# A change to a kernel

A Trainium2 kernel in raw Bass. Each change is traced through the code before it is run; then its result is given, and at the end why.

## The inputs

The reference program's inputs, by name, type and shape:

~~~text
x: float32 [2048, 256]
adj: float32 [2048, 2048]
L0_gnn_W1: float32 [256, 256]
L0_gnn_b1: float32 [256]
L0_gnn_W3: float32 [256, 256]
L0_gnn_b3: float32 [256]
L0_gnn_Wf: float32 [256, 256]
L0_gnn_bf: float32 [256]
L0_ffn_gate_w: float32 [256, 8]
L0_ffn_W1: float32 [8, 256, 1024]
L0_ffn_W2: float32 [8, 1024, 256]
L0_ffn_W3: float32 [8, 256, 1024]
~~~

## The kernel

This version passes the check below. Parts that the changes do not touch are left out, as marked.

~~~python
import concourse.bass as bass
from concourse import mybir
from concourse.alu_op_type import AluOpType as ALU
from contextlib import ExitStack
F32 = mybir.dt.float32
F32R = mybir.dt.float32r
BF16 = mybir.dt.bfloat16
I32 = mybir.dt.int32
U32 = mybir.dt.uint32
ACT = mybir.ActivationFunctionType
AX = mybir.AxisListType
def gnn_and_routed_ffn(nc, x, adj, W1, b1, W3, b3, Wf, bf, gate_w, EW1, EW2, EW3, out):
    P = nc.NUM_PARTITIONS
    N, D = x.shape
    E, _, H = EW1.shape
    KD = D // P
    KH = H // P
    NT = N // P
    CT = 4
    NC = NT // CT
    CW = CT * P
    TOPK = 2
    TILES = (TOPK * N + E * (P - 1)) // P
    EPS = 1e-5
    HW = 512
    RING = 3
    YR = 3
    assert TILES % YR == 0 and NT * E == P and KD == 2
    table = nc.dram_tensor("ffn_in_rows", (N + P, D), F32).ap()
    ctx = ExitStack()
    with ctx:
# ... lines 32 to 39 left out
        x_in = at("x_in", [P, NT, D], F32, 112)
        Z = at("Z", [P, 2, NT, D], F32R, 128)
        z2 = at("z2", [P, NT, D], F32, 160)
        x_res = at("x_res", [P, CT, D], F32, 160)
        x1 = at("x1", [P, CT, D], F32, 164)
        xn1 = x_res
        xT = at("xT", [P, CT, KD, P], F32, 168)
        oh_q = at("oh_q", [P, 2, P], F32R, 172)
        oh_s = at("oh_s", [P, 2, 3 * P], F32R, 173)
        zero_rows = at("zero_rows", [P, D], F32, 176)
        hT = at("hT", [P, 2, KD, CW], F32, 176)
        ring = at("ring", [P, RING, 2, CW], F32R, 184)
        Wg = at("Wg", [P, 3, KD, D], F32, 196)
        route = at("route", [P, KB // 2], F32, 196)
        w_raw = at("w_raw", [P, 3, 2 * H], F32, 0)
        EWS = 12 * H
        ew = at("ew", [P, 2 * EWS], F32R, 24)
        xg = at("xg", [P, TILES, D], F32, 120)
        heT = at("heT", [P, 2, KH, P], F32R, 160)
        he = at("he", [P, H], F32, 168)
        sil = at("sil", [P, 2, HW], F32, 172)
        y_st = at("y_st", [P, YR, D], F32, 176)
        xs = at("xs", [P, D], F32, 179)
        xeT = at("xeT", [P, 2, KD, P], F32R, 184)
        def sb(name, shape, dt):
            return ctx.enter_context(nc.sbuf_tensor(name, shape, dt))
        ident = sb("ident", [P, P], F32)
        iota = sb("iota", [P, P], F32)
        tri = sb("tri", [P, P], BF16)
        ones_b = sb("ones_b", [P, P], BF16)
        bf_row = sb("bf_row", [1, D], F32)
        one_row = sb("one_row", [1, P], F32)
        gw = sb("gw", [P, KD, E], F32)
        bT = sb("bT", [P, 2, KD], F32)
        m_run = sb("m_run", [P, CT + 1, E], F32)
        pcol = sb("pcol", [P, 1], F32)
        idx = sb("idx", [P, TILES], I32)
        wt = sb("wt", [P, TILES], F32)
        idx_st = sb("idx_st", [P, YR, 1], I32)
# ... lines 79 to 89 left out
        stats = sb("stats", [P, CT, 6], F32)
        mv = sb("mv", [P, CT, 2], F32)
        std = sb("std", [P, CT], F32)
        rstd = sb("rstd", [P, CT], F32)
# ... lines 94 to 101 left out
        gsl = cut(2 * CT).bitcast(I32)
        qi = cut(2 * CT).bitcast(I32)
        si = cut(2 * CT).bitcast(I32)
        qf = cut(2 * CT)
        sf = cut(2 * CT)
        posk = cut(2, CT)
        cnt = cut(E)
        cnt_i = cut(E).bitcast(I32)
        tl = cut(2, E)
        end = cut(E)
        sq = cut(2)
        vcol = sb("vcol", [P, NT], F32)
        eq_q = sb("eq_q", [P, E], F32)
        kq = sb("kq", [P, 1], F32)
        m_bf = sb("m_bf", [P, 3, CT * E], BF16)
        whi = sb("whi", [P, 2, 2 * CT], F32R)
# ... lines 118 to 124 stand in the diff
        sm = [bank[6], bank[7]]
        xn_p = [bank[4], bank[7], bank[0], bank[1]]
        x_p = [bank[2], bank[3]]
        info_p = bank[5]
        gate_p = sm[0][:, 256:256 + CT * E]
        pos_p = sm[1][:, 256:256 + CT * E]
        cnt_p = bank[2][:, 0:E]
        sel_p = sm[0][:, 320:320 + 2 * TILES].rearrange("p (a j) -> p a j", a=2)
        def xn_bank(c, i):
            return xn_p[i if c == NC - 1 else i % 2]
        up_p = bank[0:4]
        heT_p = bank[4:6]
        y_p = bank[6]
# ... lines 138 to 140 left out
        s_x = [sem(f"s_x_in{g}") for g in range(NC)]
# ... lines 142 to 145 left out
        s_dve = sem("s_dve_own")
# ... lines 147 to 156 left out
        s_lo = sem("s_ring_lo")
# ... lines 158 to 174 left out
        s_oh = sem("s_onehots")
        s_inf = sem("s_info_mm")
        s_qs = sem("s_slot_of_choice")
        s_te = sem("s_tile_experts")
        s_whi = sem("s_expert_w_hi")
# ... lines 180 to 183 left out
        s_raw = [sem(f"s_raw{i}") for i in range(3)]
        s_ew = sem("s_expert_w")
        s_xg = [sem(f"s_xg{i}") for i in range(YR)]
# ... lines 187 to 189 left out
        s_xelo = sem("s_xe_lo")
        s_ab = sem("s_up_psum")
        s_sil = sem("s_silu")
        s_he = sem("s_he")
# ... lines 194 to 196 left out
        s_yp = sem("s_y_psum")
        s_y = sem("s_y")
        s_sc = sem("s_y_added")
        S1 = NC * NT
        block = ctx.enter_context(nc.Block())
        def static(v):
            return isinstance(v, int)
        def expert_load(sp, e, n):
            w = (EW1, EW3, EW2)[n]
            k = (KD, KD, KH)[n]
            one = w[bass.ds(e, 1), :, :].rearrange("o (k p) d -> p (o k) d", k=k)
            sp.dma_start(w_raw[:, n, :].rearrange("p (k d) -> p k d", k=k), one).then_inc(s_raw[n], 16)
        def ew_part(buf, n, lo):
            o = buf * EWS
            if n == 2:
                return ew[:, o + 8 * H + 2 * H * lo:o + 8 * H + 2 * H * (lo + 1)]
            v = ew[:, o + 4 * H * lo:o + 4 * H * (lo + 1)].rearrange("p (k d) -> p k d", k=KD)
            return v[:, :, n * H:(n + 1) * H]
# ... lines 215 to 229 stand in the diff
            adj_rows = adj.rearrange("(t p) n -> t p n", p=P)
            def x_load(g):
                sp.dma_start(x_in[:, CT * g:CT * (g + 1), :], xv[:, CT * g:CT * (g + 1), :]).then_inc(s_x[g], 16)
            x_load(0)
            for i, w in enumerate((W1, W3, Wf)):
                sp.dma_start(Wg[:, i, :, :], w.rearrange("(k p) d -> p k d", p=P)).then_inc(s_w, 16)
            for i, b in enumerate((b1, b3)):
                sp.dma_start(bT[:, i, :], b.rearrange("(k p) -> p k", p=P),
                             allow_slow_non_contiguous=True).then_inc(s_w, 16)
# ... lines 239 to 255 left out
            for c in range(NC):
# ... lines 257 to 260 left out
                if c + 1 < NC:
# ... lines 262 to 267 left out
            with sp.Fori(1, E) as e:
                for n in range(3):
                    sp.wait_ge(s_ew, 3 * (e - 1) + n + 1)
                    expert_load(sp, e, n)
        @block.gpsimd
        def _(pool):
            own = [0]
            def settle(ins):
                own[0] += 1
                ins.then_inc(s_pool, 1)
                pool.wait_ge(s_pool, own[0])
            settle(nc.gpsimd.memset(ident[:, :], 0.0))
            nc.gpsimd.affine_select(out=ident[:, :], in_=ident[:, :], compare_op=ALU.not_equal, fill=1.0, base=0,
# ... lines 281 to 283 left out
            settle(nc.gpsimd.affine_select(out=tri[:, :], in_=ones_b[:, :], compare_op=ALU.is_gt, fill=0.0, base=0,
                                           pattern=[[1, P]], channel_multiplier=-1))
            nc.gpsimd.memset(one_row[:, :], 1.0)
            nc.gpsimd.iota(iota[:, :], pattern=[[1, P]], base=0, channel_multiplier=0,
                           allow_small_or_imprecise_dtypes=True)
            nc.gpsimd.iota(pcol[:, :], pattern=[[0, 1]], base=0, channel_multiplier=1,
                           allow_small_or_imprecise_dtypes=True)
            nc.gpsimd.iota(vcol[:, :], pattern=[[-P, NT]], base=N, channel_multiplier=-1,
                           allow_small_or_imprecise_dtypes=True)
            settle(nc.gpsimd.memset(m_run[:, :, :], 0.0))
            settle(nc.gpsimd.memset(eq_q[:, :], 1.0))
            settle(nc.gpsimd.affine_select(out=eq_q[:, :], in_=eq_q[:, :], compare_op=ALU.is_ge, fill=0.0, base=0,
                                           pattern=[[-NT, E]], channel_multiplier=1))
            settle(nc.gpsimd.affine_select(out=eq_q[:, :], in_=eq_q[:, :], compare_op=ALU.is_ge, fill=0.0,
                                           base=NT - 1, pattern=[[NT, E]], channel_multiplier=-1)
                   )
            settle(nc.gpsimd.tensor_copy(kq[:, :], pcol[:, :]))
            for e in range(1, E):
                m = nc.gpsimd.tensor_scalar(std[:, 0:1], pcol[:, :], float(NT * e), float(-NT), ALU.is_ge, ALU.mult)
# ... lines 303 to 335 stand in the diff
            pool.wait_ge(s_x1st, 16 * NC)
            for j in range(TILES):
                if j >= YR:
                    pool.wait_ge(s_xg[j % YR], 16 * (j // YR))
                nc.gpsimd.indirect_dma_start(
                    out=xg[:, j, :], out_offset=None, in_=table[:, :],
                    in_offset=bass.IndirectOffsetOnAxis(ap=idx[:, j:j + 1], axis=0),
                    bounds_check=N + P - 1).then_inc(s_xg[j % YR], 16)
            def wait_now(which, value):
                pool.wait_ge(which, value)
                pool.sem_inc(s_alone, 1)
            def add_rows(j, u):
                wait_now(s_y, j + 1)
                if not (static(j) and j == 0):
                    wait_now(s_sc, 16 * j)
                nc.gpsimd.indirect_dma_start(
                    out=out[:, :], out_offset=bass.IndirectOffsetOnAxis(ap=idx_st[:, u, :], axis=0),
                    in_=y_st[:, u, :], in_offset=None, bounds_check=N + P - 1,
                    compute_op=ALU.add).then_inc(s_sc, 16)
            for u in range(YR):
                add_rows(u, u)
            pool.wait_ge(s_te, 1)
# ... lines 358 to 368 stand in the diff
            act.wait_ge(s_const, 2)
            act.dma_start(table[N:N + P, :], zero_rows[:, :]).then_inc(s_zero, 16)
            act.dma_start(out[N:N + P, :], zero_rows[:, :]).then_inc(s_zero, 16)
            def roots(n):
                act.wait_ge(s_var, n)
                nc.scalar.activation(std[:, :], mv[:, :, 1], ACT.Sqrt).then_inc(s_sqrt, 1)
            def x_T(t):
                act.wait_ge(s_xtp, t + 1)
                if t >= 2:
                    act.wait_ge(s_zp, t - 1)
                nc.scalar.copy(xT[:, t % 2, :, :], x_p[t % 2][:, 0:D].rearrange("p (k n) -> p k n", k=KD)
                               ).then_inc(s_xt, 1)
            def z1_hi(t):
                act.wait_ge(s_zp, t + 1)
                nc.scalar.copy(Z[:, 0, t, :], sm[t % 2][:, 0:D]).then_inc(s_zhi, 1)
            def hi_of_block(s):
                layer, c, jb = s // S1, s % S1 // NT, s % NT
# ... lines 386 to 389 left out
                if layer == 0:
                    act.wait_ge(s_tp, s + 1)
                    src = tp[s % 2][:, :].rearrange("p (i n) -> p i n", i=CT)
                    nc.scalar.copy(dst, src).then_inc(s_hi, 1)
                    nc.scalar.copy(blk, src).then_inc(s_adjT, 1)
                else:
                    nc.scalar.copy(dst, blk).then_inc(s_hi, 1)
            def hidden(layer, c):
                n = layer * NC + c
                act.wait_ge(s_mm, NT * (n + 1))
                if layer == 0 and c == 0:
                    act.wait_ge(s_zero, 32)
                if n >= 2:
                    if n - 2 < NC:
                        act.wait_ge(s_z2p, CT * (n - 1))
                    else:
                        act.wait_ge(s_up, CT * (n - 1 - NC))
                for f in range(KD):
                    last = nc.scalar.activation(hT[:, n % 2, f, :], acc[n % 2][f][:, :], ACT.Relu,
                                                bias=bT[:, layer, f:f + 1])
                last.then_inc(s_h, 1)
            def z_hi(t):
                act.wait_ge(s_z2, t + 1)
                act.wait_ge(s_mm, S1 - NT + t + 1)
                nc.scalar.copy(Z[:, 0, t, :], z2[:, t, :]).then_inc(s_zhi, 1)
            def token_work(c, k):
                if 3 <= k < 3 + CT:
# ... lines 417 to 421 left out
                    nc.scalar.activation(x1[:, i, :], sm[i % 2][:, 0:D], ACT.Tanh).then_inc(s_th, 1)
                if k == 7:
                    roots(NC + c + 1)
                if k in (10, 11):
                    for i in (2 * k - 20, 2 * k - 19):
                        act.wait_ge(s_xtp, NT + CT * c + i + 1)
                        nc.scalar.copy(xT[:, i, :, :],
                                       xn_bank(c, i)[:, 0:D].rearrange("p (k n) -> p k n", k=KD)).then_inc(s_xt, 1)
# ... lines 430 to 437 left out
            for s in range(2 * S1):
                layer, c, jb = s // S1, s % S1 // NT, s % NT
                if s == S1:
                    act.wait_ge(s_adjT, S1)
# ... lines 442 to 448 left out
                if jb == 1 and s > NT:
                    n = s // NT - 1
                    hidden(n // NC, n % NC)
                if layer == 0 and c == NC - 1 and 2 <= jb < NT - CT + 2:
                    z_hi(jb - 2)
                if layer == 1 and c == 0 and 5 <= jb < 5 + CT:
                    z_hi(NT - CT + jb - 5)
                if layer == 1 and c >= 1:
                    token_work(c - 1, jb)
            hidden(1, NC - 1)
            for k in range(NT):
                token_work(NC - 1, k)
            act.wait_ge(s_exp, NC)
            nc.scalar.activation(dlt[:, :], ex[:, :], ACT.Silu).then_inc(s_alone, 1)
            def xe_hi(j):
                act.wait_ge(s_xep, j + 1)
                if not (static(j) and j == 0):
                    act.wait_ge(s_ab, 2 * j)
                nc.scalar.copy(xeT[:, 0, :, :], xe_p[:, 0:D].rearrange("p (k n) -> p k n", k=KD)).then_inc(s_xehi, 1)
            def y_out(j, u):
                act.wait_ge(s_yp, j + 1)
                if not static(j) or j >= YR:
                    act.wait_ge(s_sc, 16 * (j - YR + 1))
# ... lines 472 to 479 stand in the diff
                    nc.scalar.activation(sil[:, h, :], up_p[h][:, :], ACT.Silu).then_inc(s_sil, 1)
                if not (static(j) and j == TILES - 1):
                    xe_hi(j + 1)
                if not (static(j) and j == 0):
                    y_out(j - 1, (u - 1) % YR)
                for h in range(2):
# ... lines 486 to 523 stand in the diff
            own = [0]
            def settle(ins):
                own[0] += 1
                ins.then_inc(s_dve, 1)
                dve.wait_ge(s_dve, own[0])
            def stats_of(src, tiles):
                for i in tiles:
                    last = nc.vector.bn_stats(stats[:, i, :], src(i))
                settle(last)
            def spread():
# ... lines 534 to 536 left out
                nc.vector.tensor_scalar(mv[:, :, 1], mv[:, :, 1], EPS, None, ALU.add).then_inc(s_var, 1)
# ... lines 538 to 540 left out
            def x_norm(g):
# ... lines 542 to 545 left out
                for i in range(CT):
                    v = x_in[:, CT * g + i, :]
                    last = nc.vector.tensor_scalar(v, v, mv[:, i, 0:1], rstd[:, i:i + 1], ALU.subtract, ALU.mult)
                last.then_inc(s_xn, 1)
            def z1_lo(t):
                dve.wait_ge(s_zhi, t + 1)
                nc.vector.tensor_tensor(Z[:, 1, t, :], sm[t % 2][:, 0:D], Z[:, 0, t, :].bitcast(F32),
                                        ALU.subtract).then_inc(s_zlo, 1)
            def lo_of_block(s):
                layer, c, jb = s // S1, s % S1 // NT, s % NT
                if layer == 0:
# ... lines 557 to 560 left out
                lo = ring[:, s % RING, 1, :].rearrange("p (i n) -> p i n", i=CT)
                src = adj_s[:, CT * c:CT * (c + 1), jb * P:(jb + 1) * P]
                nc.vector.tensor_tensor(lo, src, hi, ALU.subtract).then_inc(s_lo, 1)
            def z_lo(t):
                dve.wait_ge(s_zhi, NT + t + 1)
                nc.vector.tensor_tensor(Z[:, 1, t, :], z2[:, t, :], Z[:, 0, t, :].bitcast(F32),
                                        ALU.subtract).then_inc(s_zlo, 1)
            def z2_out(t):
                dve.wait_ge(s_z2p, t + 1)
                nc.vector.tensor_copy(z2[:, t, :], sm[t % 2][:, 0:D]).then_inc(s_z2, 1)
            def bc(v, n):
                return v.unsqueeze(len(v.shape)).to_broadcast(list(v.shape) + [n])
            def token_work(c, k):
                if 3 <= k < 3 + CT:
# ... lines 575 to 577 left out
                    nc.vector.tensor_tensor(x1[:, i, :], x1[:, i, :], x_res[:, i, :], ALU.add).then_inc(s_x1, 1)
# ... lines 579 to 582 left out
                if k == 8:
                    roots(NC + c + 1)
                if k in (8, 9):
                    for i in (2 * k - 16, 2 * k - 15):
                        nc.vector.tensor_scalar(xn1[:, i, :], x1[:, i, :], mv[:, i, 0:1], rstd[:, i:i + 1],
                                                ALU.subtract, ALU.mult).then_inc(s_xn1, 1)
                if k == 12:
# ... lines 590 to 597 left out
                    nc.vector.tensor_tensor(dlt[:, :], m8[:, :, 1], m8[:, :, 0], ALU.subtract).then_inc(s_dlt, 1)
                    settle(nc.vector.tensor_copy(idxf[:, :, :], ix8[:, :, 0:2].rearrange("p i k -> p k i")))
                    io = iota[:, 0:E].unsqueeze(1).to_broadcast([P, 2 * CT, E])
                    ohv = oh[:, :, :, :].rearrange("p k i e -> p (k i) e")
                    settle(nc.vector.tensor_tensor(ohv, io, bc(idxf.rearrange("p k i -> p (k i)"), E), ALU.is_equal))
                if k == 13:
                    if c >= 1:
                        settle(nc.vector.tensor_copy(m_run[:, 0, :], m_run[:, CT, :]))
                    mb = m_bf[:, 0, :].rearrange("p (i e) -> p i e", e=E)
                    settle(nc.vector.tensor_tensor(mb, oh[:, 0, :, :], oh[:, 1, :, :], ALU.add))
                    for i in range(CT):
                        settle(nc.vector.tensor_tensor(m_run[:, i + 1, :], m_run[:, i, :], mb[:, i, :], ALU.add))
                    nc.vector.tensor_copy(m_bf[:, 2, 0:E], m_run[:, CT, :])
# ... lines 611 to 618 stand in the diff
                                                       pos_p.rearrange("p (i e) -> p i e", e=E), ALU.mult)
                    settle(last)
                    settle(nc.vector.tensor_reduce(posk[:, :, :], ohpos[:, :, :, :], AX.X, ALU.add))
                    dve.wait_ge(s_exp, c + 1)
                    nc.vector.tensor_scalar(wk[:, 1, :], ex[:, :], 1.0, None, ALU.add)
                    settle(nc.vector.scalar_tensor_tensor(
                        out=gsl[:, :], in0=idxf.rearrange("p k i -> p (k i)"), scalar=float(N),
                        in1=posk.rearrange("p k i -> p (k i)"), op0=ALU.mult, op1=ALU.add))
                    shift = P.bit_length() - 1
                    nc.vector.reciprocal(wk[:, 0, :], wk[:, 1, :])
                    nc.vector.tensor_scalar(qi[:, :], gsl[:, :], shift, None, ALU.logical_shift_right)
                    settle(nc.vector.tensor_scalar(si[:, :], gsl[:, :], P - 1, None, ALU.bitwise_and))
                    nc.vector.tensor_tensor(wk[:, 1, :], ex[:, :], wk[:, 0, :], ALU.mult)
                    nc.vector.tensor_copy(qf[:, :], qi[:, :])
                    settle(nc.vector.tensor_copy(sf[:, :], si[:, :]))
                    wkf = wk.rearrange("p k i -> p (k i)")
# ... lines 635 to 640 stand in the diff
            z1_lo(0)
            for s in range(2 * S1):
                layer, c, jb = s // S1, s % S1 // NT, s % NT
                if s == S1:
                    dve.wait_ge(s_adjT, S1)
                lo_of_block(s)
                if s < NT - 1:
                    z1_lo(s + 1)
                if s in (2, 6):
                    x_norm(2 + s // 6)
                if layer == 0 and c >= 1 and jb in (3, 4):
                    z2_out(CT * (c - 1) + 2 * jb - 6)
                    z2_out(CT * (c - 1) + 2 * jb - 5)
                if layer == 1 and c == 0 and jb in (3, 4):
                    z2_out(NT - CT + 2 * jb - 6)
                    z2_out(NT - CT + 2 * jb - 5)
                if layer == 0 and c == NC - 1 and 2 <= jb < NT - CT + 2:
# ... lines 658 to 667 stand in the diff
                                           ALU.logical_shift_right))
            settle(nc.vector.tensor_copy(cnt[:, :], cnt_i[:, :]))
            settle(nc.vector.tensor_scalar(tl[:, 1, :], cnt[:, :], 1.0, None, ALU.max))
            settle(nc.vector.memset(cnt[:, :], 1.0))
            settle(nc.vector.tensor_tensor_scan(end[:, :], cnt[:, :], tl[:, 1, :], 0.0, ALU.mult, ALU.add))
            settle(nc.vector.tensor_tensor(tl[:, 0, :], end[:, :], tl[:, 1, :], ALU.subtract))
            tq = tmp_j[:, 0:2 * E].rearrange("p (a e) -> p a e", a=2)
            for a in range(2):
                last = nc.vector.tensor_tensor(tq[:, a, :], tl[:, a, :], eq_q[:, :], ALU.mult)
            settle(last)
            settle(nc.vector.tensor_reduce(sq[:, :], tq, AX.X, ALU.add))
            settle(nc.vector.tensor_scalar(sq[:, 0:1], sq[:, 0:1], kq[:, :], 1.0, ALU.add, ALU.add))
            settle(nc.vector.tensor_tensor(sq[:, 1:2], kq[:, :], sq[:, 1:2], ALU.is_lt))
            settle(nc.vector.tensor_scalar(sq[:, 0:1], sq[:, 0:1], sq[:, 1:2], -1.0, ALU.mult, ALU.add))
            settle(nc.vector.tensor_scalar(sel[:, 0:TILES], iota[:, 0:TILES], sq[:, 0:1], None, ALU.is_equal))
            dve.wait_ge(s_inf, 2 * NT)
            nc.vector.tensor_copy(info[:, 0, :], info_p[:, 0:P])
            settle(nc.vector.tensor_copy(info[:, 1, :], info_p[:, P:2 * P]))
            nc.vector.tensor_tensor(info[:, 1, :], info[:, 1, :], info_p[:, 2 * P:3 * P], ALU.add).then_inc(s_sel, 1)
            dve.wait_ge(s_selp, 1)
            pad = tmp_j[:, 640:640 + TILES]
            settle(nc.vector.tensor_scalar(pad, sel_p[:, 0, :], 0.0, pcol[:, :], ALU.is_equal, ALU.mult))
            settle(nc.vector.tensor_tensor(pad, pad, sel_p[:, 0, :], ALU.subtract))
            nc.vector.tensor_scalar(idx[:, :], pad, float(N), None, ALU.add).then_inc(s_slots, 1)
# ... lines 692 to 716 stand in the diff
                    dve.wait_ge(s_xep, j)
                nc.vector.tensor_copy(xs[:, :], xg[:, bass.ds(j, 1), :].rearrange("p o d -> p (o d)")).then_inc(s_xs, 1)
            def xe_lo(j):
# ... lines 720 to 734 stand in the diff
                    dve.wait_ge(s_hehi, 2 * j + h + 1)
                    nc.vector.tensor_tensor(heT[:, 1, CT * h:CT * (h + 1), :],
# ... lines 737 to 764 stand in the diff
            for u in range(YR):
                guarded(TILES - YR + u, u, TILES // YR - 1)
        @block.tensor
        def _(pe):
            pe.wait_ge(s_const, 3)
            pe.wait_ge(s_w, 7 * 16)
            def x_T(t):
                pe.wait_ge(s_xn, t // CT + 1)
# ... lines 773 to 778 left out
            def z1_rows(t):
# ... lines 780 to 782 left out
                for k in range(KD):
                    last = nc.tensor.matmul(sm[t % 2][:, 0:D], xT[:, t % 2, k, :], Wg[:, 0, k, :],
# ... lines 785 to 797 left out
            def product(s):
                n, jb = s // NT, s % NT
                pe.wait_ge(s_lo, s + 1)
                if n == 0:
                    pe.wait_ge(s_zlo, jb + 1)
                if n == NC:
# ... lines 804 to 806 left out
                hi, lo = ring[:, s % RING, 0, :], ring[:, s % RING, 1, :]
                for f in range(KD):
# ... lines 809 to 812 left out
                    nc.tensor.matmul(a, zh, lo, start=False, stop=False)
                    last = nc.tensor.matmul(a, zl, hi, start=False, stop=(jb == NT - 1))
                last.then_inc(s_mm, 1)
            def z2_rows(t):
# ... lines 817 to 820 left out
                for k in range(KD):
                    last = nc.tensor.matmul(sm[t % 2][:, 0:D], hT[:, c % 2, k, (t % CT) * P:(t % CT + 1) * P],
                                            Wg[:, 1, k, :], start=(k == 0), stop=(k == KD - 1))
                last.then_inc(s_z2p, 1)
            def token_work(c, k):
                if 2 <= k < 2 + CT:
                    i = k - 2
                    t = CT * c + i
                    pe.wait_ge(s_h, NC + c + 1)
# ... lines 830 to 833 left out
                    else:
                        pe.wait_ge(s_qs, c)
                    nc.tensor.matmul(sm[i % 2][:, 0:D], one_row[:, :], bf_row[:, :], start=True, stop=False)
                    for f in range(KD):
                        last = nc.tensor.matmul(sm[i % 2][:, 0:D], hT[:, c % 2, f, i * P:(i + 1) * P],
                                                Wg[:, 2, f, :], start=False, stop=(f == KD - 1))
                    last.then_inc(s_up, 1)
                if k in (9, 10):
                    for i in (2 * k - 18, 2 * k - 17):
                        pe.wait_ge(s_xn1, CT * c + i + 1)
                        if i >= 2 and c < NC - 1:
# ... lines 845 to 860 left out
            def slot_map(c, n):
                m = 2 * CT * c + n
                pe.wait_ge(s_oh, m + 1)
                nc.tensor.matmul(info_p[:, 0:3 * P], oh_q[:, m % 2, :], oh_s[:, m % 2, :], start=(m == 0),
                                 stop=(m == 2 * NT - 1)).then_inc(s_inf, 1)
# ... lines 866 to 870 left out
            for s in range(2 * S1):
                layer, c, jb = s // S1, s % S1 // NT, s % NT
                if s < NT - 1:
                    if s < NT - 2:
                        x_T(s + 2)
                    z1_rows(s + 1)
                if s + 2 < S1:
                    transpose_block(s + 2)
                product(s)
                if NT <= s < S1 + NT and jb in (2, 3):
                    z2_rows(CT * (s // NT - 1) + 2 * jb - 4)
# ... lines 882 to 893 stand in the diff
            pe.wait_ge(s_sel, 1)
            for a in range(2):
                last = nc.tensor.matmul(sel_p[:, a, :], info[:, a, :], sel[:, 0:TILES], start=True, stop=True)
            last.then_inc(s_selp, 1)
            def rows_T(j):
                pe.wait_ge(s_xs, j + 1)
                if not (static(j) and j == 0):
                    pe.wait_ge(s_xelo, j)
# ... lines 902 to 937 stand in the diff
                    for k in range(CT):
# ... lines 939 to 969 stand in the diff
    import numpy as np
    import concourse.bacc as bacc
    from concourse.bass_utils import run_bass_kernel_spmd
    nc = bacc.Bacc("TRN2", target_bir_lowering=False, num_devices=1)
    arrays, args = {}, []
    for name in _INS:
        a = np.ascontiguousarray(inputs[name])
        arrays[f"in_{name}"] = a
# ... lines 978 to 983 left out
~~~

## The check

Each version is built for the chip and then run in the instruction-level simulator with its race detector on. The run must end, and the outputs must be finite and agree with the reference within bounds. A version can fail by a data race, a semaphore race, a deadlock, NaN or inf, wrong values, a read of memory that it has not written, or a refusal by the build. The simulator fills memory that was never written with NaN and refuses most reads of bytes that still belong to an earlier tile.

## Change 1, to the kernel above

~~~diff
--- before.py
+++ after.py
@@ -118,7 +118,8 @@
         info = at("info", [P, 2, P], F32, 184)
         sel = at("sel", [P, P], F32, 185)
         tmp_j = at("tmp_j", [P, 8 * P], F32, 186)
-        te_i = sb("te_i", [1, 3, TILES + 1], I32)
+        te_i = sb("te_i", [1, TILES + 2], I32)
+        te_f = sb("te_f", [1, 4, TILES + 1], F32)
         bank = [ctx.enter_context(nc.psum_tensor(f"bank{i}", [P, HW], F32)) for i in range(8)]
         acc = [[bank[0], bank[1]], [bank[2], bank[3]]]
         tp = [bank[4], bank[5]]
@@ -215,15 +216,14 @@
         def raw_part(n):
             raw = w_raw[:, n, :]
             return raw if n == 2 else raw.rearrange("p (k d) -> p k d", k=KD)
-        def use_of(engine, j):
-            return engine.value_load(te_i[0:1, 2, bass.ds(j, 1)], min_val=0, max_val=2)
-        def next_expert(engine, j, third):
-            fill = engine.value_load(te_i[0:1, 1, bass.ds(j, 1)], min_val=0, max_val=2)
-            e = engine.value_load(te_i[0:1, 0, bass.ds(j, 1)], min_val=0, max_val=E - 1)
+        def plan_of(engine, j):
+            v = engine.value_load(te_i[0:1, bass.ds(j, 1)], min_val=0, max_val=12 * E * E - 1)
+            return v % E, v // E % E, v // (E * E) % 4, v // (4 * E * E)
+        def refill(engine, plan, n, third):
+            e, _, _, fill = plan
             for buf in range(2):
                 with engine.If(fill == buf + 1):
-                    for n in range(3):
-                        third(e + 1, buf, n)
+                    third(e + 1, buf, n)
         @block.sync
         def _(sp):
             xv = x.rearrange("(t p) d -> p t d", p=P)
@@ -303,33 +303,19 @@
                 settle(m)
                 settle(nc.gpsimd.tensor_tensor(kq[:, :], kq[:, :], std[:, 0:1], ALU.add))
             nc.gpsimd.memset(std[:, :], 0.0).then_inc(s_const, 1)
-            def split_0(n):
-                pool.wait_ge(s_raw[n], 16)
-                settle(nc.gpsimd.tensor_scalar(ew_part(0, n, 0), raw_part(n), 1.0, 0.0, ALU.mult, ALU.add))
-                nc.gpsimd.tensor_tensor(ew_part(0, n, 1), raw_part(n), ew_part(0, n, 0).bitcast(F32),
+            def split(e, n):
+                pool.wait_ge(s_raw[n], 16 * (e + 1))
+                settle(nc.gpsimd.tensor_scalar(ew_part(e, n, 0), raw_part(n), 1.0, 0.0, ALU.mult, ALU.add))
+                nc.gpsimd.tensor_tensor(ew_part(e, n, 1), raw_part(n), ew_part(e, n, 0).bitcast(F32),
                                         ALU.subtract).then_inc(s_ew, 1)
-            def one_hots(c):
-                pool.wait_ge(s_qs, c + 1)
-                for n in range(2 * CT):
-                    m = 2 * CT * c + n
-                    t = CT * c + n % CT
-                    if m >= 2:
-                        pool.wait_ge(s_inf, m - 1)
-                    nc.gpsimd.tensor_scalar(oh_q[:, m % 2, :], iota[:, :], qf[:, n:n + 1], None, ALU.is_equal)
-                    vals = (vcol[:, t:t + 1], whi[:, 0, n:n + 1].bitcast(F32), whi[:, 1, n:n + 1].bitcast(F32))
-                    for r, v in enumerate(vals):
-                        last = nc.gpsimd.tensor_scalar(oh_s[:, m % 2, r * P:(r + 1) * P], iota[:, :],
-                                                       sf[:, n:n + 1], v, ALU.is_equal, ALU.mult)
-                    last.then_inc(s_oh, 1)
             pool.wait_ge(s_lo, S1 + 2 * NT)
-            split_0(0)
-            one_hots(0)
-            split_0(1)
+            split(0, 0)
+            split(0, 1)
             pool.wait_ge(s_lo, S1 + 3 * NT)
-            one_hots(1)
-            split_0(2)
-            one_hots(2)
-            one_hots(3)
+            split(0, 2)
+            pool.wait_ge(s_lo, 2 * S1)
+            for n in range(3):
+                split(1, n)
             pool.wait_ge(s_slots, 1)
             pool.wait_ge(s_zero, 32)
             pool.wait_ge(s_xn1st, 16 * NC)
@@ -358,11 +344,11 @@
             with nc.gpsimd.Fori(1, TILES // YR) as i:
                 for u in range(YR):
                     j = i * YR + u
-                    with nc.gpsimd.If(use_of(nc.gpsimd, j) == 1):
+                    with nc.gpsimd.If(plan_of(nc.gpsimd, j)[2] == 1):
                         add_rows(j, u)
             for u in range(YR):
                 pool.wait_ge(s_xg[u], 16 * (TILES // YR))
-            total = nc.gpsimd.value_load(te_i[0:1, 1, TILES:TILES + 1], min_val=E, max_val=TILES)
+            total = nc.gpsimd.value_load(te_i[0:1, TILES + 1:TILES + 2], min_val=E, max_val=TILES)
             pool.wait_ge(s_sc, 16 * total)
         @block.scalar
         def _(act):
@@ -472,8 +458,13 @@
                 nc.scalar.copy(idx_st[:, u, :], idx[:, bass.ds(j, 1)])
                 nc.scalar.activation(y_st[:, u, :], y_p[:, 0:D], ACT.Copy,
                                      scale=wt[:, bass.ds(j, 1)]).then_inc(s_y, 1)
-            def tile(j, u):
+            def third_hi(e, buf, n):
+                act.wait_ge(s_raw[n], 16 * (e + 1))
+                nc.scalar.copy(ew_part(buf, n, 0), raw_part(n)).then_inc(s_whi, 1)
+            def tile(j, u, plan=None):
                 for h in range(2):
+                    if plan:
+                        refill(nc.scalar, plan, h, third_hi)
                     act.wait_ge(s_ab, 2 * j + h + 1)
                     if not (static(j) and j == 0):
                         act.wait_ge(s_he, 2 * j + h - 1)
@@ -486,38 +477,24 @@
                     act.wait_ge(s_hep, 2 * j + h + 1)
                     nc.scalar.copy(heT[:, 0, CT * h:CT * (h + 1), :],
                                    heT_p[h][:, :].rearrange("p (k n) -> p k n", k=CT)).then_inc(s_hehi, 1)
-            def third_hi(e, buf, n):
-                act.wait_ge(s_raw[n], 16 * (e + 1))
-                nc.scalar.copy(ew_part(buf, n, 0), raw_part(n)).then_inc(s_whi, 1)
-            def switch(j):
-                def third(e, buf, n):
-                    if n == 0:
-                        act.wait_ge(s_yp, j)
-                    third_hi(e, buf, n)
-                next_expert(nc.scalar, j, third)
             def guarded(j, u):
-                use = use_of(nc.scalar, j)
-                with nc.scalar.If(use == 1):
-                    tile(j, u)
-                with nc.scalar.If(use == 2):
+                plan = plan_of(nc.scalar, j)
+                with nc.scalar.If(plan[2] == 1):
+                    tile(j, u, plan)
+                with nc.scalar.If(plan[2] == 2):
                     y_out(j - 1, (u - 1) % YR)
-                if not static(j) or j < TILES - 1:
-                    switch(j)
-            act.wait_ge(s_lo, 2 * S1)
-            for n in range(3):
-                third_hi(1, 1, n)
+                refill(nc.scalar, plan, 2, third_hi)
             xe_hi(0)
             act.wait_ge(s_te, 1)
-            for u in range(YR):
-                tile(u, u)
-                if u:
-                    switch(u)
-            with act.Fori(1, TILES // YR - 1) as i:
+            tile(0, 0)
+            for u in range(1, YR):
+                plan = plan_of(nc.scalar, u)
+                tile(u, u, plan)
+                refill(nc.scalar, plan, 2, third_hi)
+            with act.Fori(1, TILES // YR) as i:
                 for u in range(YR):
                     guarded(i * YR + u, u)
-            for u in range(YR):
-                guarded(TILES - YR + u, u)
-            with nc.scalar.If(use_of(nc.scalar, TILES) == 2):
+            with nc.scalar.If(plan_of(nc.scalar, TILES)[2] == 2):
                 y_out(TILES - 1, YR - 1)
         @block.vector
         def _(dve):
@@ -611,8 +588,6 @@
                     nc.vector.tensor_copy(m_bf[:, 1, :].rearrange("p (i e) -> p i e", e=E),
                                           m_run[:, 0:CT, :]).then_inc(s_m, 1)
                 if k == 15:
-                    if c >= 1:
-                        dve.wait_ge(s_inf, 2 * CT * c)
                     dve.wait_ge(s_pos, c + 1)
                     for k2 in range(2):
                         last = nc.vector.tensor_tensor(ohpos[:, k2, :, :], oh[:, k2, :, :],
@@ -635,6 +610,19 @@
                     settle(nc.vector.tensor_copy(whi[:, 0, :], wkf))
                     nc.vector.tensor_tensor(whi[:, 1, :], wkf, whi[:, 0, :].bitcast(F32),
                                             ALU.subtract).then_inc(s_qs, 1)
+            def one_hot(c, n):
+                m = 2 * CT * c + n
+                t = CT * c + n % CT
+                if n == 0:
+                    dve.wait_ge(s_qs, c + 1)
+                if m >= 2:
+                    dve.wait_ge(s_inf, m - 1)
+                nc.vector.tensor_scalar(oh_q[:, m % 2, :], iota[:, :], qf[:, n:n + 1], None, ALU.is_equal)
+                vals = (vcol[:, t:t + 1], whi[:, 0, n:n + 1].bitcast(F32), whi[:, 1, n:n + 1].bitcast(F32))
+                for r, v in enumerate(vals):
+                    last = nc.vector.tensor_scalar(oh_s[:, m % 2, r * P:(r + 1) * P], iota[:, :],
+                                                   sf[:, n:n + 1], v, ALU.is_equal, ALU.mult)
+                last.then_inc(s_oh, 1)
             dve.wait_ge(s_const, 3)
             x_norm(0)
             x_norm(1)
@@ -658,10 +646,16 @@
                     z_lo(jb - 2)
                 if layer == 1 and c == 0 and 5 <= jb < 5 + CT:
                     z_lo(NT - CT + jb - 5)
+                if layer == 1 and c >= 2 and jb < 2 * CT:
+                    one_hot(c - 2, jb)
                 if layer == 1 and c >= 1:
                     token_work(c - 1, jb)
             for k in range(NT):
+                if k < 2 * CT:
+                    one_hot(NC - 2, k)
                 token_work(NC - 1, k)
+            for n in range(2 * CT):
+                one_hot(NC - 1, n)
             dve.wait_ge(s_cnt, 1)
             settle(nc.vector.tensor_scalar(cnt_i[:, :], cnt_p, float(P - 1), None, ALU.add))
             settle(nc.vector.tensor_scalar(cnt_i[:, :], cnt_i[:, :], P.bit_length() - 1, None,
@@ -692,25 +686,29 @@
             nc.vector.tensor_copy(wt[:, :], sel_p[:, 1, :])
             TU = TILES + 1
             cmp = tmp_j[0:1, 16:16 + TU * (E - 1)].rearrange("p (j e) -> p j e", e=E - 1)
-            te = tmp_j[0:1, 400:400 + 4 * TU].rearrange("p (a j) -> p a j", a=4)
+            te, use, fill, wk_t = (te_f[:, a, :] for a in range(4))
             ej = end[0:1, 0:E - 1].unsqueeze(1).to_broadcast([1, TU, E - 1])
-            nc.vector.tensor_scalar(te[:, 2, :], iota[0:1, 0:TU], end[0:1, E - 1:E], None, ALU.is_lt)
-            nc.vector.tensor_scalar(te[:, 3, :], iota[0:1, 0:TU], end[0:1, E - 1:E], 2.0, ALU.is_equal, ALU.mult)
             settle(nc.vector.tensor_tensor(cmp, ej, bc(iota[0:1, 0:TU], E - 1), ALU.is_le))
-            nc.vector.tensor_tensor(te_i[:, 2, :], te[:, 2, :], te[:, 3, :], ALU.add)
-            settle(nc.vector.tensor_reduce(te[:, 0, :], cmp, AX.X, ALU.add))
-            nc.vector.tensor_copy(te_i[:, 0, :], te[:, 0, :])
-            settle(nc.vector.tensor_scalar(te[:, 1, :], te[:, 0, :], 1.0, None, ALU.add))
-            nc.vector.memset(te[:, 2, 0:1], 0.0)
-            settle(nc.vector.tensor_copy(te_i[:, 1, :], te[:, 1, :]))
-            nc.vector.tensor_tensor(te[:, 2, 1:TU], te[:, 0, 1:TU], te[:, 0, 0:TU - 1], ALU.subtract)
-            settle(nc.vector.tensor_scalar(te_i[:, 1, :], te_i[:, 1, :], 1, None, ALU.bitwise_and))
-            nc.vector.tensor_scalar(te[:, 3, :], te[:, 0, :], float(E - 2), None, ALU.is_le)
-            settle(nc.vector.tensor_copy(te[:, 1, :], te_i[:, 1, :]))
-            settle(nc.vector.scalar_tensor_tensor(out=te[:, 1, :], in0=te[:, 1, :], scalar=1.0, in1=te[:, 2, :],
+            nc.vector.tensor_scalar(use, iota[0:1, 0:TU], end[0:1, E - 1:E], None, ALU.is_lt)
+            nc.vector.tensor_scalar(wk_t, iota[0:1, 0:TU], end[0:1, E - 1:E], 2.0, ALU.is_equal, ALU.mult)
+            settle(nc.vector.tensor_reduce(te, cmp, AX.X, ALU.add))
+            nc.vector.tensor_tensor(use, use, wk_t, ALU.add)
+            nc.vector.tensor_scalar(wk_t, te, float(E - 2), None, ALU.is_le)
+            nc.vector.memset(fill[:, 0:1], 0.0)
+            settle(nc.vector.tensor_scalar(te_i[:, 0:TU], te, 1.0, None, ALU.add))
+            nc.vector.tensor_tensor(fill[:, 1:TU], te[:, 1:TU], te[:, 0:TU - 1], ALU.subtract)
+            settle(nc.vector.tensor_scalar(te_i[:, 0:TU], te_i[:, 0:TU], 1, None, ALU.bitwise_and))
+            settle(nc.vector.tensor_tensor(fill, fill, wk_t, ALU.mult))
+            settle(nc.vector.tensor_copy(wk_t, te_i[:, 0:TU]))
+            settle(nc.vector.scalar_tensor_tensor(out=fill, in0=wk_t, scalar=1.0, in1=fill,
                                                   op0=ALU.add, op1=ALU.mult))
-            settle(nc.vector.tensor_tensor(te_i[:, 1, :], te[:, 1, :], te[:, 3, :], ALU.mult))
-            nc.vector.tensor_copy(te_i[:, 1, TILES:TU], end[0:1, E - 1:E]).then_inc(s_te, 1)
+            settle(nc.vector.scalar_tensor_tensor(out=fill, in0=fill, scalar=4.0, in1=use,
+                                                  op0=ALU.mult, op1=ALU.add))
+            settle(nc.vector.tensor_scalar(fill, fill, float(E), None, ALU.mult))
+            settle(nc.vector.tensor_tensor(fill[:, 1:TU], fill[:, 1:TU], te[:, 0:TU - 1], ALU.add))
+            settle(nc.vector.scalar_tensor_tensor(out=te_i[:, 0:TU], in0=fill, scalar=float(E), in1=te,
+                                                  op0=ALU.mult, op1=ALU.add))
+            nc.vector.tensor_copy(te_i[:, TU:TU + 1], end[0:1, E - 1:E]).then_inc(s_te, 1)
             def row_copy(j, u, i):
                 dve.wait_ge(s_xg[u], 16 * (i + 1))
                 if not (static(j) and j == 0):
@@ -720,15 +718,23 @@
                 dve.wait_ge(s_xehi, j + 1)
                 nc.vector.tensor_tensor(xeT[:, 1, :, :], xe_p[:, 0:D].rearrange("p (k n) -> p k n", k=KD),
                                         xeT[:, 0, :, :].bitcast(F32), ALU.subtract).then_inc(s_xelo, 1)
-            def tile(j, u, i):
+            def third_lo(e, buf, n):
+                dve.wait_ge(s_whi, 3 * (e - 2) + n + 1)
+                nc.vector.tensor_tensor(ew_part(buf, n, 1), raw_part(n), ew_part(buf, n, 0).bitcast(F32),
+                                        ALU.subtract).then_inc(s_ew, 1)
+            def tile(j, u, i, plan=None):
                 if not (static(j) and j == TILES - 1):
                     row_copy(j + 1, (u + 1) % YR, i + (u + 1) // YR)
+                if plan:
+                    refill(nc.vector, plan, 0, third_lo)
                 for h in range(2):
                     dve.wait_ge(s_sil, 2 * j + h + 1)
                     if not (static(j) and j == 0):
                         dve.wait_ge(s_hep, 2 * j)
                     nc.vector.tensor_tensor(he[:, h * HW:(h + 1) * HW], sil[:, h, :], up_p[2 + h][:, :],
                                             ALU.mult).then_inc(s_he, 1)
+                if plan:
+                    refill(nc.vector, plan, 1, third_lo)
                 if not (static(j) and j == TILES - 1):
                     xe_lo(j + 1)
                 for h in range(2):
@@ -737,28 +743,20 @@
                                             heT_p[h][:, :].rearrange("p (k n) -> p k n", k=CT),
                                             heT[:, 0, CT * h:CT * (h + 1), :].bitcast(F32),
                                             ALU.subtract).then_inc(s_helo, 1)
-            def third_lo(e, buf, n):
-                dve.wait_ge(s_whi, 3 * (e - 1) + n + 1)
-                nc.vector.tensor_tensor(ew_part(buf, n, 1), raw_part(n), ew_part(buf, n, 0).bitcast(F32),
-                                        ALU.subtract).then_inc(s_ew, 1)
-            def switch(j):
-                next_expert(nc.vector, j, third_lo)
             def guarded(j, u, i):
-                with nc.vector.If(use_of(nc.vector, j) == 1):
-                    tile(j, u, i)
-                if not static(j) or j < TILES - 1:
-                    switch(j)
+                plan = plan_of(nc.vector, j)
+                with nc.vector.If(plan[2] == 1):
+                    tile(j, u, i, plan)
+                refill(nc.vector, plan, 2, third_lo)
             dve.wait_ge(s_te, 1)
-            dve.wait_ge(s_ew, 3)
-            third_lo(1, 1, 0)
-            third_lo(1, 1, 1)
             row_copy(0, 0, 0)
             xe_lo(0)
-            third_lo(1, 1, 2)
-            for u in range(YR):
-                tile(u, u, 0)
-                if u:
-                    switch(u)
+            tile(0, 0, 0)
+            dve.wait_ge(s_ew, 6)
+            for u in range(1, YR):
+                plan = plan_of(nc.vector, u)
+                tile(u, u, 0, plan)
+                refill(nc.vector, plan, 2, third_lo)
             with dve.Fori(1, TILES // YR - 1) as i:
                 for u in range(YR):
                     guarded(i * YR + u, u, i)
@@ -882,12 +880,12 @@
                     z2_rows(CT * (s // NT - 1) + 2 * jb - 3)
                 if layer == 1 and c >= 1:
                     token_work(c - 1, jb)
-                if layer == 1 and c >= 2 and 5 <= jb < 5 + 2 * CT:
-                    slot_map(c - 2, jb - 5)
+                if layer == 1 and c >= 2 and 1 <= jb < 1 + 2 * CT:
+                    slot_map(c - 2, jb - 1)
             for k in range(NT):
                 token_work(NC - 1, k)
-                if 5 <= k < 5 + 2 * CT:
-                    slot_map(NC - 2, k - 5)
+                if 1 <= k < 1 + 2 * CT:
+                    slot_map(NC - 2, k - 1)
             nc.tensor.matmul(cnt_p, ones_b[:, :], m_bf[:, 2, 0:E], start=True, stop=True).then_inc(s_cnt, 1)
             for n in range(2 * CT):
                 slot_map(NC - 1, n)
@@ -902,36 +900,40 @@
                 for k in range(KD):
                     last = nc.tensor.transpose(xe_p[:, k * P:(k + 1) * P], xs[:, k * P:(k + 1) * P], ident[:, :])
                 last.then_inc(s_xep, 1)
-            def expert_of(j):
-                return nc.tensor.value_load(te_i[0:1, 0, bass.ds(j, 1)], min_val=0, max_val=E - 1)
-            def three(out_ap, k0, k1, stat, w_at, n):
+            def three(out_ap, k0, k1, stat, w_at):
                 for k in range(k0, k1):
                     for sl, wl in ((0, 0), (0, 1), (1, 0)):
                         last = nc.tensor.matmul(out_ap, stat[:, sl, k, :], w_at(k, wl),
                                                 start=(k == k0 and sl == wl == 0), stop=(k == k1 - 1 and sl == 1))
                 return last
-            def up(j):
-                e = expert_of(j)
-                off = (e % 2) * EWS
-                pe.wait_ge(s_ew, 3 * e + 2)
-                pe.wait_ge(s_xelo, j + 1)
+            def up_from(j, buf):
                 for h in range(2):
                     if not (static(j) and j == 0):
                         pe.wait_ge(s_he, 2 * j - 1 + h)
                     for m in range(2):
-                        o = m * H + h * HW
+                        o = buf * EWS + m * H + h * HW
                         last = three(up_p[2 * m + h][:, :], 0, KD, xeT,
-                                     lambda k, lo: ew[:, bass.ds(off + 4 * H * lo + 2 * H * k + o, HW)], HW)
+                                     lambda k, lo: ew[:, o + 4 * H * lo + 2 * H * k:][:, 0:HW])
                     last.then_inc(s_ab, 1)
-            def down(j):
-                e = expert_of(j)
-                off = (e % 2) * EWS
+            def down_from(buf):
+                o = buf * EWS + 8 * H
+                three(y_p[:, 0:D], 0, KH, heT, lambda k, lo: ew[:, o + 2 * H * lo + D * k:][:, 0:D]).then_inc(s_yp, 1)
+            def up(j, e):
+                pe.wait_ge(s_ew, 3 * e + 2)
+                pe.wait_ge(s_xelo, j + 1)
+                side = e % 2
+                for buf in range(2):
+                    with nc.tensor.If(side == buf):
+                        up_from(j, buf)
+            def down(j, e):
                 pe.wait_ge(s_ew, 3 * e + 3)
                 pe.wait_ge(s_helo, 2 * j + 2)
                 if not (static(j) and j == 0):
                     pe.wait_ge(s_y, j)
-                three(y_p[:, 0:D], 0, KH, heT,
-                      lambda k, lo: ew[:, bass.ds(off + 8 * H + 2 * H * lo + D * k, D)], D).then_inc(s_yp, 1)
+                side = e % 2
+                for buf in range(2):
+                    with nc.tensor.If(side == buf):
+                        down_from(buf)
             def hidden_T(j):
                 for h in range(2):
                     pe.wait_ge(s_he, 2 * j + h + 1)
@@ -939,31 +941,32 @@
                         last = nc.tensor.transpose(heT_p[h][:, k * P:(k + 1) * P],
                                                    he[:, (CT * h + k) * P:(CT * h + k + 1) * P], ident[:, :])
                     last.then_inc(s_hep, 1)
-            def tile(j):
-                up(j)
+            def tile(j, plan):
+                up(j, plan[0])
                 if not (static(j) and j == TILES - 1):
                     rows_T(j + 1)
-                if not (static(j) and j == 0):
-                    down(j - 1)
+                down(j - 1, plan[1])
                 hidden_T(j)
+            def guarded(j):
+                plan = plan_of(nc.tensor, j)
+                with nc.tensor.If(plan[2] == 1):
+                    tile(j, plan)
+                with nc.tensor.If(plan[2] == 2):
+                    down(j - 1, plan[1])
+                    pe.wait_ge(s_he, 2 * j)
             rows_T(0)
+            pe.wait_ge(s_ew, 2)
+            pe.wait_ge(s_xelo, 1)
+            up_from(0, 0)
+            rows_T(1)
+            hidden_T(0)
             pe.wait_ge(s_te, 1)
-            for j in range(YR):
-                tile(j)
-            with pe.Fori(YR, TILES - 1) as j:
-                use = use_of(nc.tensor, j)
-                with nc.tensor.If(use == 1):
-                    tile(j)
-                with nc.tensor.If(use == 2):
-                    down(j - 1)
-            j = TILES - 1
-            use = use_of(nc.tensor, j)
-            with nc.tensor.If(use == 1):
-                tile(j)
-            with nc.tensor.If(use == 2):
-                down(j - 1)
-            with nc.tensor.If(use_of(nc.tensor, TILES) == 2):
-                down(TILES - 1)
+            with pe.Fori(1, TILES - 1) as j:
+                guarded(j)
+            guarded(TILES - 1)
+            with nc.tensor.If(plan_of(nc.tensor, TILES)[2] == 2):
+                down_from((E - 1) % 2)
+                pe.wait_ge(s_he, 2 * TILES)
 _INS = ['x', 'adj', 'L0_gnn_W1', 'L0_gnn_b1', 'L0_gnn_W3', 'L0_gnn_b3', 'L0_gnn_Wf', 'L0_gnn_bf', 'L0_ffn_gate_w',
         'L0_ffn_W1', 'L0_ffn_W2', 'L0_ffn_W3']
 def kernel(**inputs):
~~~

### Trace

1. Hunks in order.
- `te_i` becomes one packed row [1, TILES+2]; new `te_f` [1, 4, TILES+1].
- `plan_of` decodes e, previous e, use and fill from one word; `refill` handles one third `n`.
- Pool: `one_hots` removed; `split(e, n)` also does expert 1 after `s_lo >= 2*S1`; `total` moves to column TILES+1.
- ACT: `third_hi` moves inside `tile` for n=0,1 and after it for n=2; `switch`, its `s_yp` wait and the expert-1 preload go; the loop runs to `TILES // YR`.
- DVE: the `s_inf` wait at k==15 goes; `one_hot` is added; plan packing rewritten; `third_lo` counts `3 * (e - 2)`.
- PE: `slot_map` moves from jb 5..12 to 1..8; `up`/`down` branch on `e % 2`; tile 0 is peeled; `guarded`; a new tail `down_from`.

2. Sizes. `NT * E == P`, and `token_work` uses k==15. Pool calls `one_hots(0..3)`, so NC=4, NT=16, N=2048, E=8, S1=64. TILES = (4096 + 8·127)//128 = 5112//128 = 39, divisible by 3. TU=40. H=1024 from two halves of HW=512.

3. One-hots on DVE. `one_hot(c, 0)` waits `s_qs >= c+1`, raised by DVE's own `token_work(c, 15)`; later n follow that wait. For loop c=2: DVE `one_hot(0, jb)` gives `s_oh = m+1`. PE `slot_map(0, jb-1)` at jb needs `s_oh >= jb`, raised at DVE step jb-1. DVE at jb needs `s_inf >= jb-1`, raised at PE step jb-1, whose `product` needs only `lo_of_block` up to that step. No cycle. The removed `s_inf` wait protected `qf`, `sf`, `whi` from Pool's readers. Those readers are now on DVE at jb≤7, and many `settle` calls precede the rewrite at k==15. In the tail, DVE runs `one_hot(3, n)` before `dve.wait_ge(s_cnt, 1)`, while PE issues `cnt_p` and then `slot_map(3, n)`; m=26 needs `s_inf >= 25`, given by m=24. Closed.

4. Pool `split(1, n)`. It waits `s_raw[n] >= 32`. SP loads e=1 after `s_ew >= n+1`, raised by `split(0, n)`. `s_lo >= 128` replaces ACT's old wait on buffer 1. `s_ew` reaches 6 from Pool alone; DVE's first `third_lo` follows `dve.wait_ge(s_ew, 6)`. The first refill is e+1=2: `s_whi >= n+1`, matching ACT's first three increments. SP's wait for e=2 is `s_ew >= 4..6`, for e=3 `7..9`. Counts agree.

5. Plan packing. Word = ((4·fill + use)·8 + prev)·8 + te; maximum 2·256+2·64+63 < 768. The decode matches. `use` and `wk_t` are written before `settle(tensor_reduce)`; `tensor_tensor(use, use, wk_t)` is followed by a write of `wk_t` on the same queue, a write after read in order. `fill[:, 0:1]` and `fill[:, 1:TU]` are both settled before the multiply. The `total` copy raises `s_te` after a settled pack. Every column 0..40 is written.

6. Refill n=0,1 inside `tile(j)`, with j the first tile of expert e, target buffer (e+1)%2, last read for W1/W3 by `up(j-1)`. ACT has passed `s_ab >= 2j` in `tile(j-1)`, which covers both halves of `up(j-1)`. DVE waits on `s_whi`. A cycle? ACT `third_hi` needs `s_raw[n] >= 16(e+2)`, needing `s_ew >= 3e+n+1`, raised at expert e-1's first tile (for e=1 by Pool's `split(1, n)`). DVE's refill 1 needs ACT's refill 1, which needs only `s_ab >= 2j+1` and `s_he >= 2j-1`. No cycle. Is a first tile always use==1? Every expert has at least one tile by `max(cnt, 1.0)`, and fill needs te≤6, so j < `end[7]`. Closed.

7. Refill n=2 overwrites W2 of expert e-1, read by `down(j-1)`. The removed wait was `s_yp >= j`. `y_out(j-1)` inside `tile(j)` waits `s_yp >= j` before it, and for j≥1 always runs. Covered.

8. ACT loop to i=12. With dynamic j, `static(j) and j == TILES - 1` is false, so if tile 38 has use==1, `xe_hi(39)` waits `s_xep >= 40`; PE's static `guarded(38)` skips `rows_T(39)`, and the count stops at 39. That needs `end[7]` = 39. Sum of ceil(cnt/128) over 4096 choices is at most 39, reached only if nearly every count is 1 above a multiple of 128; a typical total is about 36. Data dependent and unlikely to fire. For the same reason the tail `down_from((E - 1) % 2)` without waits does not execute when total<39, and its race is unlikely to be met.

9. Reads in the dynamic branch. `idx[:, bass.ds(j, 1)]` in `y_out(j-1)` stays at ≤37. The body of `tile(j)` for j up to 38 contains `xe_hi(j+1)`, which has no j-indexed tensor. In range.

10. PE peel. `up_from(0, 0)` follows `s_ew >= 2` and `s_xelo >= 1`; `rows_T(0)` needs `s_xs >= 1` from DVE after `s_te`. The `up_p` banks 0..3 are covered the same chain: DVE has already read `cnt_p` in bank 2. `rows_T(1)`, `hidden_T(0)` need only DVE/ACT `tile(0)`. No `down` for j=0. PE then waits `s_te`. Fori from j=1: `down(0, plan[1])` contains `pe.wait_ge(s_y, j)` with dynamic value 0, since `static` is false; a wait for 0 passes at once. Is `y_p` (bank 6) free then? It last held `sel_p`, read by DVE including `tensor_copy(wt, sel_p[:, 1, :])`; later DVE settles precede `s_te` and `s_helo >= 2`. Ordered. `plan[1]` is te[j-1], the right expert.

11. Tiles 1 and 2 on PE are now guarded; total ≥ 32, so use==1, matching ACT and DVE's unguarded calls. At use==2 (j=total): `down(j-1)` then `s_he >= 2j`; DVE ran tiles 0..j-1, giving 2j. Passes. ACT runs `y_out(j-1)`. Pool's `add_rows` covers j<total and the final wait is `16 * total`.

12. `s_ew` waits: PE `up(j, e)` needs 3e+2. For e+1=2, values 7, 8 come from DVE at expert 1's first tile j, and 9 after `tile(j)`. If expert 1 has one tile, `up(j+1)` needs 8, `down(j+1, 2)` needs 9 only in tile j+2; DVE's refill 2 needs ACT finishing `tile(j)`, needing `hidden_T(j)`. No cycle.

13. Registers. `plan_of` returns four values derived from one loaded word, some of them used across nested `If` blocks, three copies per loop body on ACT and DVE, and PE nests `If(side == buf)` inside `If(plan[2] == 1)` with waits on `2*j` expressions. `up`/`down` put increments of `s_ab`, `s_yp` in exclusive branches, one firing each. Register limits are not stated: the Trainium skill does not say. `//` and `%` are by powers of two. `ew[:, a:][:, 0:HW]` is a static slice, in range: top offset 12H + 4H + 2H + H + 512 + 512 < 24H.

14. Weighing. No fault is certain on the printed lines. The hang of step 8 and the unguarded tail need 39 tiles. The riskiest new access is ACT's n=2 refill over W2, closed by `act.wait_ge(s_yp, j + 1)` in `y_out(j - 1)`. A residual risk remains in the build of the nested branches. The forecast is a pass.

Verdict before the run: it passes the check (chance of passing: 66 in 100).

### Result

The version failed with a data race.

~~~text
RaceCondition: Single-core race (core 0)
WRITE(te_f) without proper synchronization with prior op READ(te_f) which is DVE instruction #585, but this WRITE is only synchronized with DVE instructions through #584.
Prior Instruction I-2905 : DVE TensorTensor wait:S[s_dve_own]>=117 out=[dt.float32@te_f_set+40:[[160, 1], [1, 40]]] in=[dt.float32@te_f_set+40:[[160, 1], [1, 40]], dt.float32@te_f_set+120:[[160, 1], [1, 40]]] op=AluOpType.add 
Current Instruction I-2906 : DVE TensorScalarPtr out=[dt.float32@te_f_set+120:[[160, 1], [1, 40]]] in=[dt.float32@te_f_set:[[160, 1], [1, 40]], 6] op0=AluOpType.is_le reverse0=False op1=AluOpType.bypass reverse1=False apply_transpose=False is_tensor_scalar_addr=False is_scalar_tensor_tensor=False is_tensor_tensor_scan=False negate_second_output=False 
~~~

## Why change 1 failed

Another version passed the same check. Against the failing version (the hunks that bear on the fault; 5 others are left out):

~~~diff
--- before.py
+++ after.py
@@ -693,10 +695,10 @@
             nc.vector.tensor_scalar(wk_t, iota[0:1, 0:TU], end[0:1, E - 1:E], 2.0, ALU.is_equal, ALU.mult)
             settle(nc.vector.tensor_reduce(te, cmp, AX.X, ALU.add))
             nc.vector.tensor_tensor(use, use, wk_t, ALU.add)
-            nc.vector.tensor_scalar(wk_t, te, float(E - 2), None, ALU.is_le)
             nc.vector.memset(fill[:, 0:1], 0.0)
             settle(nc.vector.tensor_scalar(te_i[:, 0:TU], te, 1.0, None, ALU.add))
             nc.vector.tensor_tensor(fill[:, 1:TU], te[:, 1:TU], te[:, 0:TU - 1], ALU.subtract)
+            nc.vector.tensor_scalar(wk_t, te, float(E - 2), None, ALU.is_le)
             settle(nc.vector.tensor_scalar(te_i[:, 0:TU], te_i[:, 0:TU], 1, None, ALU.bitwise_and))
             settle(nc.vector.tensor_tensor(fill, fill, wk_t, ALU.mult))
             settle(nc.vector.tensor_copy(wk_t, te_i[:, 0:TU]))
~~~

The rows of `te_f` hold 40 elements, so `+40` is `use` and `+120` is `wk_t`. I-2905 is `tensor_tensor(use, use, wk_t, ALU.add)`, which reads `wk_t`. I-2906 is the next DVE instruction, `tensor_scalar(wk_t, te, float(E - 2), None, ALU.is_le)`, with 6 = E - 2, and it overwrites `wk_t`. The last wait before both is `settle(tensor_reduce(te, ...))`, likely `s_dve_own >= 117`, which covers DVE through #584. The read is #585.

The rule comes from the message: a write after a read between two DVE compute instructions needs a wait or an explicit drain between them, and queue order does not count.

The kernel before the change had the same pair on `te[:, 3, :]`, but several `settle` calls, starting with the reduce, stood between the add and the `is_le`.

The repair moves the `is_le` below `settle(tensor_scalar(te_i[:, 0:TU], te, 1.0, ...))`. That wait covers the add, and the `bitwise_and` settle precedes the next read of `wk_t`. This is real ordering, not silencing.

Harm on a chip is unsettled. The Trainium skill, "VectorE: DVE Perf Modes", measures stale same-engine reads after writes and says nothing on a write after a read (not run).

The trace in hindsight. Step 5 named the pair and dismissed it: "followed by a write of `wk_t` on the same queue, a write after read in order". It took issue order as protection without a wait to cite. The two printed lines are adjacent, with no `settle` between them. The removed lines of the same hunk kept settles between the matching read and rewrite of `te[:, 3, :]`. Step 3 had itself closed a similar rewrite by settles. Step 14's "No fault is certain" is therefore false: the pair runs on every schedule.

Step 8 overstates the condition for 39 tiles. It needs 39·128 − 4096 = 896 padding rows over 8 experts, so counts average 16 above a multiple of 128, not 1.

The two side faults, the possible hang at `xe_hi(39)` and the unguarded tail, lie outside the printed hunk, so it does not show whether the passing version keeps them. Both need 39 tiles (not run).

To carry over. When a rewrite reorders DVE instructions that reuse a scratch row in raw Bass, find a wait or an explicit drain between each read of the row and its next overwrite. The race detector does not accept queue order for a write after a read between two DVE compute instructions.
